# A change to a kernel

A Trainium2 kernel in raw Bass. Each change is traced through the code before it is run; then its result is given, and at the end why.

## The kernel

This version passes the check below. Parts that the changes do not touch are left out, as marked.

~~~python
from contextlib import ExitStack
import numpy as np
import concourse.bass as bass
from concourse import mybir
F32 = mybir.dt.float32
F32R = mybir.dt.float32r
BF16 = mybir.dt.bfloat16
I32 = mybir.dt.int32
ALU = mybir.AluOpType
ACT = mybir.ActivationFunctionType
AX_X = mybir.AxisListType.X
ds = bass.ds
P = 128
GROUP = 512
TPQ = GROUP // P
QPI = 4
STEP = 4
RING = 4
EPS = 1e-5
def upto(i, per, j):
# ... lines 21 to 26 stand in the diff
              W1_s, W1_v, W2_s, W2_v, Wq, Wk, Wv, Wo, bo, Ins_tk, gate_w, expert_w, expert_b, gamma_w, beta_w,
              rmod_w, out):
    N, D = x.shape
    E, R = edge_attr_20.shape
    C = W_in2f_s.shape[0]
    KD = D // P
    NB = 10
    NT = N // NB
# ... lines 35 to 45 stand in the diff
    SPARE = NCOL - FULL
    REC = 4 * C + 8
    COLS = RING * STEP
    STEPS = -(-RC1 // STEP)
    LOOPED = STEPS * STEP
    MSG = 8 * C
    Y0 = float(1.0 / np.sqrt(4.0 * np.pi))
    assert NB * NT == N and NT <= P and C == P and RC1 <= LOOPED <= NCOL and REM % 32 == 0 and OUT == D
    rec_dram = nc.dram_tensor("edge_records", [NCOL * P, REC], F32, kind="Internal").ap()
    SLOTS = (2 * N + X8 * (P - 1)) // P
    REGION = NB * P
    xs_dram = nc.dram_tensor("expert_inputs", [X8 * REGION + 2 * NB * (P - NT), D], F32, kind="Internal").ap()
# ... lines 58 to 60 left out
    with ctx:
        def sb(name, shape, dt=F32):
            return ctx.enter_context(nc.sbuf_tensor(name, shape, dt))
        def sem(name):
            return ctx.enter_context(nc.semaphore(name))
        def sems(name, n):
            return [sem(f"{name}{k}") for k in range(n)]
        PS = ctx.enter_context(nc.psum_tensor("PS", [P, 8, 512], F32))
        X = sb("X", [P, NB, D])
        ident = sb("ident", [P, P])
        iota_f = sb("iota_f", [P, P])
        ones = sb("ones", [P, 320])
# ... lines 73 to 78 left out
        small = sb("small", [P, 640])
# ... lines 80 to 84 left out
        stats = small[:, 48:108].rearrange("p (t s) -> p t s", s=6)
        aggr = small[:, 108:128].rearrange("p (t s) -> p t s", s=2)
        mxq, mxk = small[:, 128:136], small[:, 136:144]
        smq, smk = small[:, 144:152], small[:, 152:160]
# ... lines 89 to 107 stand in the diff
        r2_words = 16384
        r1_words = 27840
        r2_base = nc.sbuf_base
        RR = sb("RR", [P, r2_words + r1_words])
        R2, R1 = RR[:, 0:r2_words], RR[:, r2_words:r2_words + r1_words]
        at = [0]
# ... lines 114 to 121 left out
        CHUNK = 8
        CHUNKS = -(-STEPS // CHUNK)
        Fe = r2(2 * CHUNK * STEP * R).rearrange("p (h c r) -> p h c r", h=2, r=R)
        at[0] = -(-at[0] // 8) * 8
# ... lines 126 to 137 left out
        def rounded(name, word, shape, base=r1_base):
# ... lines 139 to 154 left out
        c1 = Carve(2 * D)
# ... lines 156 to 166 left out
        c1 = Carve(2 * D + COLS * REC + COLS + 4 * 512 + 2 * P)
        empty = c1(REC)
        blank = empty[:, 0:D]
        sorted_at = c1.at
        rcut = c1(RC1)
        srci = c1(RC1).bitcast(I32)
        srcf, bkt, rnk, tA, tB = [c1(RC1) for _ in range(5)]
# ... lines 174 to 180 stand in the diff
        c1.at = acc_at
        vn_at = c1.at
        VN = c1(NB * D).rearrange("p (t n) -> p t n", t=NB)
        kn_at = c1.at
# ... lines 185 to 196 left out
        gamT = c1(KD * X8).rearrange("p (k e) -> p k e", k=KD)
        rmod = c1(KD * X8).rearrange("p (k e) -> p k e", k=KD)
        BSL = 2
        bslot = [R1[:, vn_at + n * KD * D:vn_at + (n + 1) * KD * D].rearrange("p (k n) -> p k n", k=KD)
# ... lines 201 to 207 stand in the diff
        wf2_low = rounded("wf2_low", D, [P, 4, C])
        c2 = Carve(2 * D)
        ST = c2(COLS * REC).rearrange("p (s r) -> p s r", r=REC)
        idxst = c2(COLS).bitcast(I32)
# ... lines 212 to 221 left out
        block_mask = [R1[:, w:w + RC1] for w in mask_at]
        RBS, GBS, MBS, OHS, PSS = 6, 5, 2, 3, 4
# ... lines 224 to 231 left out
        OH = below(OHS * TPQ * P).rearrange("p (s t n) -> p s t n", s=OHS, t=TPQ)
        MB = below(MBS * TPQ * MROWS * C).rearrange("p (s t k n) -> p s t k n", s=MBS, t=TPQ, k=MROWS)
        def record_slot(q):
            return RB[:, (q + 4) % RBS, 0:tiles_in(q)]
# ... lines 236 to 249 left out
        XGS, YBS = 4, 4
# ... lines 251 to 289 left out
        c4.at = -(-c4.at // 8) * 8
# ... lines 291 to 307 left out
        def beta_round(e):
            return len([b for b in range(e) if beta_slot(b) == beta_slot(e)])
# ... lines 310 to 316 stand in the diff
            return 16 * sum(tiles_in(u) for u in range(q % GBS, q + 1, GBS))
        def all_gathers(k):
            return 16 * sum(tiles_in(u) for u in range(k, GROUPS, GBS))
        consts = sem("constants_ready")
        pool_step = sem("pool_step")
        dve_step = sem("dve_step")
# ... lines 323 to 336 left out
        q_norm, k_norm, v_ready = sem("q_normal"), sem("k_normal"), sem("v_ready")
        qT_psum, qT_ready = sem("qT_psum"), sem("qT_ready")
# ... lines 339 to 344 stand in the diff
        mo_psum, mo_ready = sem("context_wo_psum"), sem("context_wo_ready")
        y_psum, mix_added = sem("mix_psum"), sem("mix_added")
# ... lines 347 to 360 left out
        scattered = sems("step_scattered", RING)
        indirect_turn = sem("indirect_turn")
        rec_in = sems("record_in", RBS)
# ... lines 364 to 368 left out
        summed, flushed = sem("tile_summed"), sem("group_added")
# ... lines 370 to 386 left out
        comb_ready, combT_psum, combT_ready = sem("combine_ready"), sem("combineT_psum"), sem("combineT_ready")
        bias_psum, bias_added = sem("expert_bias_psum"), sem("expert_bias_added")
# ... lines 389 to 395 stand in the diff
        eo_psum, yb_ready = sem("expert_psum"), sem("expert_rows_ready")
        y_out = [(beta_in[k], 16 * len([e for e in range(X8) if beta_slot(e) == k])) for k in range(BSL)]
        y_out += [(x_in[k], 32) for k in range(YBS - BSL)]
        YGS = RING + 1
# ... lines 400 to 415 left out
        TILE_STEP, PER = 3, 6
        CTX_STEP = TILE_STEP + PER * NB - 1
        WO_STEP = CTX_STEP + 2
        BETA_PER = 2
        early = 4
        beta_step = [CTX_STEP - PER * (early - n) for n in range(early)]
# ... lines 422 to 431 stand in the diff
        def w_bank(m, j):
            return 3 + (m * STEP + j) % 3
        def exists(i, c):
            return not isinstance(i, int) or RING * i + c < STEPS
        def columns_of(i, c):
            first = (i * RING + c) * STEP
            return slice(first, first + STEP) if isinstance(i, int) else ds(first, STEP)
        @block.sync
        def _(sp):
            xv = x.rearrange("(t p) d -> p t d", p=NT)
            def load_x(ts, s):
                for rows in row_parts:
                    sp.dma_start(X[rows, ts, :], xv[rows, ts, :]).then_inc(s, 16)
            def load_projection(dest, wt, s):
                sp.dma_start(dest[:, 0, :], wt[0:C, :]).then_inc(s, 16)
                sp.dma_start(dest[:, 1:KD, :], wt[C:D, :].rearrange("(c i) n -> c i n", i=3)).then_inc(s, 16)
            def load_features(k):
                first = k * CHUNK * STEP
                n = min(CHUNK * STEP, FULL - first)
                rows = edge_attr_20[0:P * FULL, :].rearrange("(p c) r -> p c r", p=P)
                sp.dma_start(Fe[:, k % 2, 0:n, :], rows[:, first:first + n, :]).then_inc(f_in[k % 2], 16)
                if k == CHUNKS - 1:
                    sp.dma_start(Fe[0:REM, k % 2, n, :], edge_attr_20[P * FULL:E, :]).then_inc(f_in[k % 2], 16)
            def blank_region(e):
                rows = xs_dram[e * REGION:(e + 1) * REGION, :].rearrange("(p c) d -> p c d", p=P)
                sp.dma_start(rows, blank.unsqueeze(1).to_broadcast([P, NB, D])).then_inc(regions_blank, 16)
# ... lines 458 to 484 left out
            sp.dma_start(bo_b, bo.rearrange("(o n) -> o n", o=1).to_broadcast([P, D])).then_inc(bo_in, 16)
# ... lines 486 to 506 left out
            for c in range(RING):
                sp.wait_ge(scattered[c], landed(c))
# ... lines 509 to 516 stand in the diff
                    sp.wait_ge(g_ready, q - RBS + 1)
                    sp.wait_ge(pc_ready, tiles(q - RBS + 1))
                    sp.wait_ge(d_ready, q - RBS + 1)
# ... lines 520 to 528 stand in the diff
            sp.wait_ge(b_ready, GROUPS)
            sp.wait_ge(summed, NCOL)
# ... lines 531 to 535 left out
            def load_slot(n):
                if n >= XGS:
                    sp.wait_ge(xg_psum, n - XGS + 1)
                sp.dma_start(XG[:, n % XGS, :], xs_dram[n * REGION:n * REGION + P, :]).then_inc(slot_in(n)[0], 16)
# ... lines 540 to 547 left out
            for t in range(NB):
                sp.wait_ge(final, 2 * (t + 1))
                for rows in row_parts:
                    sp.dma_start(out[t * NT:(t + 1) * NT, :][rows, :], X[rows, t, :]).then_inc(o_out, 16)
# ... lines 552 to 555 left out
        def _(pool):
            steps = [0]
            def step(ins):
                steps[0] += 1
                ins.then_inc(pool_step, 1)
                pool.wait_ge(pool_step, steps[0])
# ... lines 562 to 568 left out
            g.dma_start(rraw[0:REM, FULL, :], edge_attr_3[P * FULL:E, :]).then_inc(edge_in, 16)
            for dest, values in ((srci, src), (dsti, dst)):
                v = values.rearrange("(n o) -> n o", o=1)
                g.dma_start(dest[:, 0:FULL], values[0:P * FULL].rearrange("(p c) -> p c", p=P)).then_inc(edge_in, 16)
                g.dma_start(dest[0:REM, FULL:RC1], v[P * FULL:E, :]).then_inc(edge_in, 16)
            step(g.memset(ones[:, :], 1.0))
            step(g.memset(ident[:, :], 0.0))
            step(g.affine_select(out=ident[:, :], in_=ident[:, :], compare_op=ALU.not_equal, fill=1.0, base=0,
                                 pattern=[[-1, P]], channel_multiplier=1))
            step(g.affine_select(out=ltri[:, :], in_=ones[:, 0:P], compare_op=ALU.is_gt, fill=0.0, base=0,
                                 pattern=[[1, P]], channel_multiplier=-1))
            g.iota(iota_f[:, :], pattern=[[1, P]], base=0, channel_multiplier=0,
                   allow_small_or_imprecise_dtypes=True).then_inc(consts, 1)
            g.memset(meta[:, :, :], 0.0)
            g.iota(kd[:, :], pattern=[[P, SPARE]], base=-REM, channel_multiplier=1,
                   allow_small_or_imprecise_dtypes=True).then_inc(consts, 1)
# ... lines 585 to 587 left out
            g.dma_start(rcut[:, 0:FULL], edge_weight[0:P * FULL].rearrange("(p c) -> p c", p=P)).then_inc(rcut_in, 16)
# ... lines 589 to 606 left out
            g.affine_select(out=two_rows, in_=ones[:, 0:P], compare_op=ALU.is_gt, fill=0.0, base=2, pattern=[[0, P]],
# ... lines 608 to 614 stand in the diff
            pool.wait_ge(wf_in, 16 * 7)
# ... lines 616 to 622 left out
            g.tensor_scalar(b2f[:, 0:C], b2f[:, 0:C], float(np.sqrt(3.0)), None, ALU.mult).then_inc(w_ordered, 1)
# ... lines 624 to 626 left out
            g.tensor_tensor(b2f, b2f, b2scr, ALU.subtract).then_inc(w_ordered, 1)
# ... lines 628 to 630 left out
            def spare_record(c):
                g.indirect_dma_start(out=rec_dram, out_offset=bass.IndirectOffsetOnAxis(ap=posi[:, c:c + 1], axis=0),
                                     in_=empty, in_offset=None).then_inc(empty_scattered, 16)
            def scatter(i, c):
                for j in range(c * STEP, (c + 1) * STEP):
                    if j % STEP == 0:
                        pool.wait_ge(w_act, upto(i, RING, c))
                    else:
                        pool.wait_ge(w_dve, upto(i, RING * (STEP - 1), c * (STEP - 1) + j % STEP - 1))
                    pool.wait_ge(staged, upto(i, RING, c))
                    pool.sem_inc(indirect_turn, 1)
                    place = bass.IndirectOffsetOnAxis(ap=idxst[:, j:j + 1], axis=0)
                    g.indirect_dma_start(out=rec_dram, out_offset=place,
# ... lines 644 to 654 stand in the diff
                step(g.tensor_tensor(pd, passed[:, :, 0], passed[:, :, 1], ALU.add))
                step(g.tensor_tensor(pd, pd, kd, ALU.add))
                step(g.tensor_copy(posi[REM:P, FULL:RC1], pd[REM:P, 0:1]))
                g.tensor_copy(posi[:, RC1:NCOL], pd[:, 1:SPARE]).then_inc(places_ready, 1)
# ... lines 659 to 672 stand in the diff
                pool.sem_inc(indirect_turn, 1)
                for t in range(tiles_in(q)):
                    idx = record_slot(q)[:, t, 4 * C + 4:4 * C + 5].bitcast(I32)
# ... lines 676 to 678 left out
            def fill_tables():
                for k in range(2):
                    g.iota(xrow[:, k, :], pattern=[[P - NT, NB]], base=X8 * REGION + k * NB * (P - NT) - NT,
                           channel_multiplier=1)
                    g.iota(yrow[:, k, :], pattern=[[0, NB]], base=0, channel_multiplier=0)
                g.iota(own0, pattern=[[P, X8]], base=0, channel_multiplier=0, allow_small_or_imprecise_dtypes=True)
                g.iota(region0, pattern=[[REGION, X8]], base=0, channel_multiplier=0,
                       allow_small_or_imprecise_dtypes=True)
                g.iota(slot_no, pattern=[[1, MORE]], base=0, channel_multiplier=0,
                       allow_small_or_imprecise_dtypes=True)
                g.iota(slot_pos, pattern=[[0, MORE]], base=0, channel_multiplier=1,
                       allow_small_or_imprecise_dtypes=True)
                g.memset(cum[0:NT, 0, :], 0.0).then_inc(tables, 1)
            def dispatch(t):
                pool.wait_ge(rows_ready, [b for b, (t0, n) in enumerate(batches) if t0 <= t < t0 + n][0] + 1)
# ... lines 694 to 705 left out
            for n in range(X8, SLOTS):
                pool.wait_ge(xg_psum, n - XGS + 1)
# ... lines 708 to 721 left out
        def _(act):
# ... lines 723 to 755 left out
            def stage_f(m):
# ... lines 757 to 762 left out
                first = m % CHUNK * STEP
# ... lines 764 to 933 left out
            act.wait_ge(summed, NCOL)
# ... lines 935 to 972 left out
        def _(dve):
            v = nc.vector
            steps = [0]
            def step(ins):
                steps[0] += 1
                ins.then_inc(dve_step, 1)
                dve.wait_ge(dve_step, steps[0])
# ... lines 980 to 994 left out
            def normal(t):
                if t >= XNS:
                    dve.wait_ge(xT_psum, t - XNS + 1)
                v.tensor_scalar(XN[0:NT, t % XNS, :], X[0:NT, t, :], mean[0:NT, t:t + 1], rstd[0:NT, t:t + 1],
                                ALU.subtract if t < 2 else ALU.add, ALU.mult).then_inc(xn_ready, 1)
# ... lines 1000 to 1013 left out
            def count_block(t):
                mask = block_mask[t]
                step(v.tensor_scalar(mask, bkt, float(t), None, ALU.is_equal))
                step(v.tensor_tensor_scan(tB, ones[:, 0:RC1], mask, 0.0, ALU.mult, ALU.add))
                v.tensor_copy(cnt[:, t:t + 1], tB[:, RC1 - 1:RC1]).then_inc(counts_ready, 1)
                step(v.tensor_tensor(tC, mask, tB, ALU.mult))
# ... lines 1020 to 1070 stand in the diff
                    dve.wait_ge(qT_psum, t)
                src3 = PS[0:NT, bank, :].rearrange("p (h d) -> p h d", h=HEADS)
                step(v.reduce_max(mx[0:NT, :], src3, AX_X))
# ... lines 1074 to 1083 left out
            def stage_f_low(i, c):
                m = i * RING + c
                dve.wait_ge(f_high, m + 1)
                first = m % CHUNK * STEP
                v.tensor_tensor(feature_halves(m)[:, :, :, 32:32 + R], twice(Fe[:, m // CHUNK % 2, first:first + STEP, :]),
                                feature_halves(m)[:, :, :, 0:R].bitcast(F32), ALU.subtract).then_inc(f_staged, 1)
# ... lines 1090 to 1123 left out
            step(v.tensor_copy(meta[:, 0:RC1, 5], rcut))
            block_bases()
# ... lines 1126 to 1132 stand in the diff
                v.tensor_copy(ST[:, c * STEP:(c + 1) * STEP, 4 * C:REC], meta[:, cols, :])
                v.tensor_copy(idxst[:, c * STEP:(c + 1) * STEP], posi[:, cols]).then_inc(staged, 1)
            def hidden(i, c):
                m = i * RING + c
# ... lines 1137 to 1143 left out
            def low(i, c):
# ... lines 1145 to 1147 left out
                if real((m - 1) * STEP):
                    dve.wait_ge(w_psum, (m - 1) * STEP)
                v.tensor_tensor(h_low[:, h, :], hT[:, h, :], h_high[:, h, :].bitcast(F32), ALU.subtract)\
                    .then_inc(hl_ready, 1)
            def column(i, c, j):
                m = i * RING + c
                dve.wait_ge(w_psum, m * STEP + j + 1)
# ... lines 1155 to 1174 left out
            def router_parts():
# ... lines 1176 to 1179 left out
                v.tensor_copy(mi_bc, mi.unsqueeze(2).to_broadcast([P, KD, P])).then_inc(z_ready, 1)
# ... lines 1181 to 1187 left out
            def add_mix(n):
                dve.wait_ge(y_psum, n + 1)
                v.tensor_tensor(X[0:NT, MIX[n], :], X[0:NT, MIX[n], :], PS[0:NT, 6 + n % 2, :], ALU.add)\
                    .then_inc(mix_added, 1)
# ... lines 1192 to 1204 left out
            def expert_rows():
                dve.wait_ge(beta_psum, X8)
# ... lines 1207 to 1224 stand in the diff
            def filters(m):
                i, c = divmod(m, RING)
                t, r = divmod(m - TILE_STEP, PER)
                if m == 1:
# ... lines 1229 to 1236 stand in the diff
                if exists(i, c + 2):
                    hidden(i, c + 2)
# ... lines 1239 to 1256 left out
                if m in beta_step:
                    beta_parts(beta_step.index(m))
                if WO_STEP <= m < WO_STEP + KD:
                    context_bias(m - WO_STEP)
# ... lines 1261 to 1267 stand in the diff
            low(0, 0)
            stage_f_low(0, 4)
# ... lines 1270 to 1272 left out
                dve.wait_ge(tab_out[s], 32 * (NB // 2))
            for m in range(STEPS):
# ... lines 1275 to 1281 stand in the diff
                                record_slot(q)[:, :, 0:2 * C].rearrange("p t (k n) -> p k t n", k=2),
                                gb[:, :, 1, :].unsqueeze(1).to_broadcast([P, 2, n, C]), ALU.mult).then_inc(g_ready, 1)
            def onehot_of(q, t):
                if t >= tiles_in(q):
                    return
                if q >= OHS and t == 0:
                    dve.wait_ge(summed, tiles(q - OHS + 1))
# ... lines 1289 to 1291 left out
            def dot_first(q):
                p = message_slot(q)
                dve.wait_ge(pc_ready, tiles(q + 1))
# ... lines 1295 to 1304 left out
            def message_b(q):
                m = message_slot(q)
                dve.wait_ge(dot_sum, 2 * q + 2)
                if q >= MBS:
# ... lines 1309 to 1321 stand in the diff
            zero_sums(0)
            for n in range(NB):
# ... lines 1324 to 1329 left out
                if n == 4:
                    for c in range(RING):
                        dve.wait_ge(scattered[c], landed(c))
                    dve.wait_ge(empty_scattered, 16 * (NCOL - LOOPED))
# ... lines 1334 to 1348 left out
            for q in range(2, GROUPS + 3):
                new, old = q < GROUPS, q <= GROUPS
                if new:
                    scalar_parts(q)
                    onehot_of(q, 0)
# ... lines 1354 to 1360 stand in the diff
                    onehot_of(q, 1)
                if old:
# ... lines 1363 to 1374 left out
            def add_gnn(t):
# ... lines 1376 to 1379 left out
                v.tensor_tensor(xi, xi, gnn[:, C:D].rearrange("p (i c) -> p c i", i=3), ALU.add).then_inc(x1_ready, 1)
# ... lines 1381 to 1393 left out
            def choose(b):
                t0, n = batches[b]
                ts = slice(t0, t0 + n)
                dve.wait_ge(logit_read, t0 + n)
# ... lines 1398 to 1422 left out
            def places(b):
                t0, n = batches[b]
# ... lines 1425 to 1543 left out
        def _(pe):
            te = nc.tensor
# ... lines 1546 to 1641 left out
            def mix(n):
# ... lines 1643 to 1645 left out
                if n >= 2:
                    pe.wait_ge(mix_added, n - 1)
# ... lines 1648 to 1673 left out
            te.matmul(PS[:, 3, :], ones2[:, :], b2hl[:, :], start=True, stop=True).then_inc(b2_psum, 1)
# ... lines 1675 to 1684 left out
            def layer2(i, c, j):
# ... lines 1686 to 1689 left out
                if column >= 0 and column % STEP == 0:
                    pe.wait_ge(w_act, column // STEP + 1)
                elif column >= 0:
                    pe.wait_ge(w_dve, column // STEP * (STEP - 1) + column % STEP)
# ... lines 1694 to 1741 left out
            pe.wait_ge(h_ready, STEPS)
            pe.wait_ge(fT_ready, STEPS)
# ... lines 1744 to 1766 stand in the diff
                if t >= 2:
# ... lines 1768 to 1770 left out
                if t - 4 in PLACED:
                    pe.wait_ge(rows_ready, PLACED.index(t - 4) + 1)
# ... lines 1773 to 1815 left out
            def earlier_choices(b):
                t0, n = batches[b]
# ... lines 1818 to 1821 left out
                chosen, passed = [x[0:NT, t0:t0 + n, :].rearrange("p t e -> p (t e)") for x in (sel, cum)]
                te.matmul(PS[0:NT, place_bank[b], 0:n * X8], ltri[0:NT, 0:NT], chosen, start=True, stop=False)
                te.matmul(PS[0:NT, place_bank[b], 0:n * X8], ones[0:NT, 0:NT], passed, start=False, stop=True)\
                    .then_inc(place_psum, 1)
                if b == len(batches) - 1:
# ... lines 1827 to 1833 stand in the diff
            for t in range(NODE_STEPS):
# ... lines 1835 to 1854 left out
            def slot_product(n):
                if n < X8:
                    word = n * KD * OUT
                    pe.wait_ge(we_split_l, n + 1)
                else:
                    pe.wait_ge(slots_ready, 1)
                    word = pe.value_load(slot_word[0:1, n - X8:n - X8 + 1], min_val=0, max_val=(X8 - 1) * KD * OUT)
# ... lines 1862 to 1895 left out
def kernel(**inputs):
# ... lines 1897 to 1900 left out
    for name in _INS:
        a = np.ascontiguousarray(inputs[name])
        arrays[f"in_{name}"] = a
        args.append(nc.dram_tensor(f"in_{name}", a.shape, mybir.dt.from_np(a.dtype), kind="ExternalInput").ap())
    shape = tuple(np.shape(inputs["x"]))
    args.append(nc.dram_tensor("out_0", shape, F32, kind="ExternalOutput").ap())
    gps_layer(nc, *args)
    return run_bass_kernel_spmd(nc, [arrays], core_ids=[0]).results[0]["out_0"]
~~~

## The check

Each version is built for the chip and then run in the instruction-level simulator with its race detector on. The run must end, and the outputs must be finite and agree with the reference within bounds. A version can fail by a data race, a semaphore race, a deadlock, NaN or inf, wrong values, a read of memory that it has not written, or a refusal by the build. The simulator fills memory that was never written with NaN and refuses most reads of bytes that still belong to an earlier tile. The race detector takes semaphore waits and drains, with what follows from them, as order. Queue order serves between TensorE's matmuls and transposes, except in the row-tile case below; on another engine it does not order a compute instruction's write after an earlier compute instruction's read, whatever the distance. It also counts as data races, when nothing orders them, two engines on one PSUM bank and 32-partition quadrant, reads included; two matmuls from different row tiles of one tiling mode into one bank and quadrant; and two Pool instructions in which different Q7 cores both read or both write the same 16 partitions, the cores being counted from each operand's start partition. A wait on an engine's compute instruction covers its earlier compute instructions. Most reads of SBUF or PSUM bytes last written under another tensor's name are refused, padding included.

## Change 1, to the kernel above

~~~diff
--- before.py
+++ after.py
@@ -21,6 +21,42 @@
     return i * per + (j + 1)
 def whole(i, s, n):
     return i * (QPI * n) + (s + 1) * n
+def run_counts(tiles, blocks, sizes):
+    left, counts = tiles, []
+    for size in sizes:
+        counts.append((left - blocks * (size - 1)) // size)
+        left -= counts[-1] * size
+    assert left == 0 and min(counts) >= blocks
+    return counts
+def run_order(sizes, counts):
+    large, middle, quad = [[(level, j) for j in range(counts[level])] for level in range(3)]
+    pairs, singles = [[(level, j) for j in range(counts[level])] for level in (3, 4)]
+    mixed = []
+    while pairs or singles:
+        group, room = [], TPQ
+        if pairs:
+            group.append(pairs.pop(0))
+            room -= 2
+        while room and len(singles) * 2 > len(pairs) * 2 and singles:
+            group.append(singles.pop(0))
+            room -= 1
+        while room >= 2 and pairs:
+            group.append(pairs.pop(0))
+            room -= 2
+        mixed.append(group)
+    order = []
+    def whole_run(run):
+        order.extend([(run, at, TPQ)] for at in range(0, sizes[run[0]], TPQ))
+    while large or middle or quad or mixed:
+        if large:
+            whole_run(large.pop(0))
+        if mixed:
+            order.append([(run, 0, sizes[run[0]]) for run in mixed.pop(0)])
+        if middle:
+            whole_run(middle.pop(0))
+        if quad:
+            whole_run(quad.pop(0))
+    return order
 def real(count):
     return not isinstance(count, int) or count >= 1
 def gps_layer(nc, x, src, dst, edge_attr_20, edge_attr_3, edge_weight, W_in2f_s, W_in2f_v, Wf1, bf1, Wf2, bf2,
@@ -35,11 +71,15 @@
     HEADS, DH = 8, 64
     X8, OUT = expert_w.shape[0], expert_w.shape[2]
     NI = Ins_tk.shape[1]
-    HALF = GROUP // 2
-    PAIRS = NB
-    QUADS = -(-((E + NB * (HALF - 1)) // HALF - PAIRS) // 2)
-    GROUPS = QUADS + PAIRS
-    NCOL = QUADS * TPQ + PAIRS * TPQ // 2
+    NCOL = (E + NB * (P - 1)) // P
+    SIZES = (16, 8, 4, 2, 1)
+    LEVELS = len(SIZES)
+    RUNS_OF = run_counts(NCOL, NB, SIZES)
+    MAXRUNS = max(RUNS_OF)
+    SCHEDULE = run_order(SIZES, RUNS_OF)
+    RUN = [piece[0] for group in SCHEDULE for piece in group]
+    RUN = [r for n, r in enumerate(RUN) if r not in RUN[:n]]
+    RUNS, GROUPS = len(RUN), len(SCHEDULE)
     FULL = E // P
     REM = E - FULL * P
     RC1 = FULL + 1
@@ -89,19 +129,23 @@
         cnt = small[:, 160:170]
         tot = small[:, 170:180]
         pref = small[:, 180:190]
-        ngf = small[:, 190:200]
-        endg = small[:, 200:210]
-        base = small[:, 210:220]
+        ntile = small[:, 190:200]
+        ustart = small[:, 200:210]
+        cursor = small[:, 210:220]
         off = small[:, 220:230]
         cumt = small[:, 230:240]
         mi = small[:, 266:270]
-        fill, filled, first, cpad = [small[:, 294 + 2 * NB * k:294 + 2 * NB * (k + 1)] for k in range(4)]
-        halves, startq, npair, endp, startp, packed = [small[:, 374 + NB * k:374 + NB * (k + 1)] for k in range(6)]
+        filled, first, cpad, rest, parts, begun = [small[:, 294 + NB * k:294 + NB * (k + 1)] for k in range(6)]
+        ends = small[:, 354:354 + LEVELS * NB].rearrange("p (z b) -> p z b", b=NB)
+        shifts = small[:, 404:404 + LEVELS * NB].rearrange("p (z b) -> p z b", b=NB)
         newton = small[:, 284:294]
         gcol = small[:, 278:279]
         tie = small[:, 468:532].rearrange("p (a b) -> p a b", b=X8)
         ints = sb("ints", [P, 16], I32)
-        goff = sb("goff", [P, GROUPS], I32)
+        places_of = sb("run_places", [P, LEVELS * (NB + 1)]).rearrange("p (z b) -> p z b", b=NB + 1)
+        run_no, run_tile = [sb(name, [P, LEVELS * MAXRUNS]).rearrange("p (z j) -> p z j", j=MAXRUNS)
+                            for name in ("run_numbers", "run_tiles")]
+        run_row, goff = [sb(name, [P, LEVELS * MAXRUNS], I32) for name in ("run_first_rows", "run_sums")]
         half = sb("half", [P, 2])
         eps_col = half[:, 1:2]
         bb = sb("bb", [P, D])
@@ -174,7 +218,8 @@
         listed_at = c1.at
         tC, tD = [c1(RC1) for _ in range(2)]
         kd, pd = c1(SPARE), c1(SPARE)
-        passed = c1(SPARE * 2 * NB).rearrange("p (c b) -> p c b", b=2 * NB)
+        passed = c1(SPARE * NB).rearrange("p (c b) -> p c b", b=NB)
+        c1(max(0, listed_at + 2 * D - c1.at))
         WK = c1(KD * D).rearrange("p (k n) -> p k n", k=KD)
         wo = WK
         assert c1.at <= acc_at
@@ -201,7 +246,9 @@
                  for n in range(BSL)]
         assert BSL * KD <= NB
         bsum_at = [sorted_at, sorted_at + D, sorted_at + 2 * D, listed_at, listed_at + D, mi_at, mi_at + D, mi_at + 2 * D]
-        assert sorted_at + 3 * D <= sorted_at + 5 * RC1 and listed_at + 2 * D <= listed_at + 2 * RC1 + 2 * SPARE * (NB + 1)
+        assert sorted_at + 3 * D <= sorted_at + 5 * RC1 and LEVELS * MAXRUNS * NB <= 2 * RC1
+        run_cmp = R1[:, listed_at - 2 * RC1:listed_at - 2 * RC1 + LEVELS * MAXRUNS * NB]\
+            .rearrange("p (z j b) -> p z j b", z=LEVELS, j=MAXRUNS)
         bsum = [R1[:, w:w + D] for w in bsum_at]
         acc = R1[:, acc_at:r1_words]
         wf2_high = rounded("wf2_high", 0, [P, 4, C])
@@ -310,7 +357,17 @@
         def landed(c):
             return 16 * STEP * len(range(c, STEPS, RING))
         def tiles_in(q):
-            return TPQ if q < QUADS else TPQ // 2
+            return sum(n for _, _, n in SCHEDULE[q])
+        def table_entry(run):
+            return run[0] * MAXRUNS + run[1]
+        def run_of_tile(q):
+            return [(RUN.index(run), at + t) for run, at, n in SCHEDULE[q] for t in range(n)]
+        def runs_ending(q):
+            return [RUN.index(run) for run, at, n in SCHEDULE[q] if at + n == SIZES[run[0]]]
+        def records(q):
+            return 16 * sum(len(SCHEDULE[u]) for u in range(q % RBS, q + 1, RBS))
+        def all_records(k):
+            return 16 * sum(len(SCHEDULE[u]) for u in range(k, GROUPS, RBS))
         def tiles(q):
             return sum(tiles_in(u) for u in range(q))
         def gathers(q):
@@ -339,6 +396,7 @@
         counts_ready, counts_psum = sem("counts_ready"), sem("counts_psum")
         counts_read, places_ready = sem("counts_read"), sem("spare_places_ready")
         spare_bases = sem("spare_bases_ready")
+        runs_ready = sem("run_tables_ready")
         moments, squares = sem("row_means"), sem("row_squares")
         empty_ready, empty_scattered = sem("empty_record_ready"), sem("empty_scattered")
         ctx_psum, ctx_ready = sem("context_psum"), sem("context_added")
@@ -389,7 +447,7 @@
         def slot_in(n):
             k = n % XGS
             if n < X8:
-                return rec_in[k], 16 * (len(range(k, GROUPS, RBS)) + n // XGS + 1)
+                return rec_in[k], all_records(k) + 16 * (n // XGS + 1)
             return gathered[k], all_gathers(k) + 16 * len(range(X8 + k, n + 1, XGS))
         xg_psum, xs_ready = sem("slot_rowsT_psum"), sem("slot_rowsT_ready")
         xl_ready = sem("slot_rowsT_low_ready")
@@ -422,10 +480,9 @@
         beta_step += list(range(CTX_STEP, CTX_STEP + X8 * KD // BETA_PER - early))
         unit_step = [max(beta_step[(e + 1) * KD // BETA_PER - 1] + 2, CTX_STEP + 2 + e) for e in range(X8)]
         BB_STEP = unit_step[-1] + 1
-        GOFF_STEP = WO_STEP + 1
-        SPARE_FIRST = 9
-        spare_step = [10 * (n + 1) for n in range(NCOL - LOOPED - SPARE_FIRST)]
-        assert spare_step[-1] < STEPS
+        LEVEL_STEP = [TILE_STEP + PER * (z + 1) - 1 for z in range(LEVELS)]
+        TABLE_STEP = LEVEL_STEP[-1] + PER
+        assert FULL // STEP == STEPS - 1
         ZERO_PARTS = NB
         assert BB_STEP < STEPS and WO_STEP + KD < BB_STEP
         SHIFT_SLOT, COMB_SLOT = X8, X8 + 4
@@ -509,8 +566,7 @@
             sp.wait_ge(empty_scattered, 16 * (NCOL - LOOPED))
             sp.wait_ge(router_ready, 1)
             sp.wait_ge(regions_blank, 16 * X8)
-            quad_rows, pair_rows = [r.rearrange("(g p t) r -> g p (t r)", p=P, t=n) for r, n in
-                                    ((rec_dram[0:QUADS * GROUP, :], TPQ), (rec_dram[QUADS * GROUP:, :], TPQ // 2))]
+            sp.wait_ge(runs_ready, 1)
             for q in range(GROUPS):
                 if q >= RBS:
                     sp.wait_ge(onehot, tiles(q - RBS + 1))
@@ -520,9 +576,14 @@
                     sp.wait_ge(b_ready, q - RBS + 1)
                 if q == LATE_RECORDS:
                     sp.wait_ge(y_psum, NB)
-                rows = quad_rows[q] if q < QUADS else pair_rows[q - QUADS]
-                sp.dma_start(record_slot(q).rearrange("p t r -> p (t r)"), rows)\
-                    .then_inc(rec_in[q % RBS], 16)
+                t0 = 0
+                for run, at, n in SCHEDULE[q]:
+                    c = table_entry(run)
+                    row = sp.value_load(run_row[0:1, c:c + 1], min_val=0, max_val=(NCOL - SIZES[run[0]]) * P)
+                    rows = rec_dram[ds(row + at * P, n * P), :].rearrange("(p t) r -> p (t r)", t=n)
+                    sp.dma_start(record_slot(q)[:, t0:t0 + n].rearrange("p t r -> p (t r)"), rows)\
+                        .then_inc(rec_in[q % RBS], 16)
+                    t0 += n
             sp.wait_ge(onehot, NCOL)
             sp.wait_ge(d_ready, GROUPS)
             sp.wait_ge(pc_ready, NCOL)
@@ -608,7 +669,12 @@
                             channel_multiplier=-1)
             g.affine_select(out=tie, in_=ones[:, 0:X8 * X8].rearrange("p (a b) -> p a b", b=X8), compare_op=ALU.is_gt,
                             fill=0.0, base=0, pattern=[[1, X8], [-1, X8]], channel_multiplier=0)
-            g.iota(goff[:, :], pattern=[[1, GROUPS]], base=0, channel_multiplier=0)
+            g.iota(run_no, pattern=[[0, LEVELS], [1, MAXRUNS]], base=0, channel_multiplier=0,
+                   allow_small_or_imprecise_dtypes=True)
+            for z, size in enumerate(SIZES):
+                g.iota(run_tile[:, z, :], pattern=[[size, MAXRUNS]], base=0, channel_multiplier=0,
+                       allow_small_or_imprecise_dtypes=True)
+                g.memset(places_of[:, z, NB:NB + 1], float(NCOL - RUNS_OF[z] * size))
             g.memset(ctxT[:, :, :].rearrange("p k n -> p (k n)"), 0.0).then_inc(consts, 1)
             g.memset(empty, 0.0).then_inc(empty_ready, 1)
             pool.wait_ge(b2_in, 16)
@@ -644,11 +710,10 @@
                                          in_=ST[:, j, :], in_offset=None).then_inc(scattered[c], 16)
             def spare_places():
                 pool.wait_ge(spare_bases, 1)
-                step(g.tensor_tensor(passed, kd.unsqueeze(2).to_broadcast([P, SPARE, 2 * NB]),
-                                     cpad.unsqueeze(1).to_broadcast([P, SPARE, 2 * NB]), ALU.subtract))
+                step(g.tensor_tensor(passed, kd.unsqueeze(2).to_broadcast([P, SPARE, NB]),
+                                     cpad.unsqueeze(1).to_broadcast([P, SPARE, NB]), ALU.subtract))
                 step(g.tensor_scalar(passed, passed, 0.0, 1.0, ALU.max, ALU.min))
-                step(g.tensor_tensor(passed, passed, fill.unsqueeze(1).to_broadcast([P, SPARE, 2 * NB]), ALU.mult))
-                step(g.tensor_tensor(passed[:, :, 0:NB], passed[:, :, 0:NB], passed[:, :, NB:2 * NB], ALU.add))
+                step(g.tensor_tensor(passed, passed, tot.unsqueeze(1).to_broadcast([P, SPARE, NB]), ALU.mult))
                 step(g.tensor_tensor(passed[:, :, 0:4], passed[:, :, 0:4], passed[:, :, 4:8], ALU.add))
                 step(g.tensor_tensor(passed[:, :, 0:2], passed[:, :, 0:2], passed[:, :, 2:4], ALU.add))
                 step(g.tensor_tensor(passed[:, :, 0:2], passed[:, :, 0:2], passed[:, :, 8:10], ALU.add))
@@ -659,14 +724,12 @@
                 pool.wait_ge(places_ready, 1)
             spare_places()
             pool.wait_ge(empty_ready, 1)
-            for n in range(SPARE_FIRST):
+            for n in range(NCOL - LOOPED):
                 spare_record(LOOPED + n)
             for m in range(STEPS):
                 scatter(m // RING, m % RING)
-                if m in spare_step:
-                    spare_record(LOOPED + SPARE_FIRST + spare_step.index(m))
             for q in range(GROUPS):
-                pool.wait_ge(rec_in[q % RBS], 16 * (q // RBS + 1))
+                pool.wait_ge(rec_in[q % RBS], records(q))
                 if q >= GBS:
                     pool.wait_ge(pc_ready, tiles(q - GBS + 1))
                     pool.wait_ge(summed, tiles(q - GBS + 1))
@@ -1020,51 +1083,56 @@
                 step(v.tensor_tensor(rnk, rnk, tC, ALU.add))
             def block_bases():
                 dve.wait_ge(counts_psum, 1)
-                step(v.tensor_copy(pref, PS[:, 7, 0:NB]))
+                step(v.tensor_scalar(pref, PS[:, 7, 0:NB], -1.0, None, ALU.add))
                 v.tensor_copy(tot, PS[:, 7, NB:2 * NB]).then_inc(counts_read, 1)
                 dve.wait_ge(counts_read, 1)
-                step(v.tensor_scalar(ints[:, 0:NB], tot, float(HALF - 1), None, ALU.add))
-                step(v.tensor_scalar(ints[:, 0:NB], ints[:, 0:NB], HALF.bit_length() - 1, None, ALU.arith_shift_right))
-                step(v.tensor_copy(halves, ints[:, 0:NB]))
-                step(v.tensor_scalar(ints[:, 0:NB], ints[:, 0:NB], 1, None, ALU.arith_shift_right))
-                step(v.tensor_copy(ngf, ints[:, 0:NB]))
-                step(v.tensor_tensor_scan(endg, ones[:, 0:NB], ngf, 0.0, ALU.mult, ALU.add))
-                step(v.tensor_tensor(startq, endg, ngf, ALU.subtract))
-                v.tensor_scalar(startq, startq, float(QUADS), None, ALU.min)
-                step(v.tensor_scalar(endg, endg, float(QUADS), None, ALU.min))
-                step(v.tensor_tensor(ngf, endg, startq, ALU.subtract))
-                step(v.scalar_tensor_tensor(npair, ngf, -2.0, halves, ALU.mult, ALU.add))
-                step(v.tensor_tensor_scan(endp, ones[:, 0:NB], npair, 0.0, ALU.mult, ALU.add))
-                step(v.tensor_tensor(startp, endp, npair, ALU.subtract))
-                v.scalar_tensor_tensor(packed, startp, float(P), endg, ALU.mult, ALU.add)
-                v.tensor_scalar(first[:, 0:NB], startq, float(GROUP), None, ALU.mult)
-                v.tensor_scalar(first[:, NB:2 * NB], startp, float(HALF), float(QUADS * GROUP), ALU.mult, ALU.add)
-                step(v.scalar_tensor_tensor(fill[:, 0:NB], ngf, float(GROUP), tot, ALU.mult, ALU.min))
-                v.scalar_tensor_tensor(off, pref, -1.0, first[:, 0:NB], ALU.add, ALU.add)
-                step(v.tensor_tensor(fill[:, NB:2 * NB], tot, fill[:, 0:NB], ALU.subtract))
-                step(v.tensor_tensor_scan(filled, ones[:, 0:2 * NB], fill, 0.0, ALU.mult, ALU.add))
+                step(v.tensor_scalar(ints[:, 0:NB], tot, float(P - 1), None, ALU.add))
+                step(v.tensor_scalar(ints[:, 0:NB], ints[:, 0:NB], P.bit_length() - 1, None, ALU.arith_shift_right))
+                step(v.tensor_copy(ntile, ints[:, 0:NB]))
+                step(v.tensor_tensor_scan(ustart, ones[:, 0:NB], ntile, 0.0, ALU.mult, ALU.add))
+                v.tensor_tensor_scan(filled, ones[:, 0:NB], tot, 0.0, ALU.mult, ALU.add)
+                step(v.tensor_tensor(ustart, ustart, ntile, ALU.subtract))
+                step(v.scalar_tensor_tensor(off, ustart, float(P), pref, ALU.mult, ALU.add))
+                v.scalar_tensor_tensor(first, ustart, float(P), tot, ALU.mult, ALU.add)
+                v.tensor_copy(rest, ntile)
+                v.tensor_copy(cursor, ustart)
                 step(v.tensor_tensor(cpad, first, filled, ALU.subtract))
-                v.scalar_tensor_tensor(cpad, cpad, -1.0, fill, ALU.add, ALU.add).then_inc(spare_bases, 1)
+                v.tensor_scalar(cpad, cpad, -1.0, None, ALU.add).then_inc(spare_bases, 1)
             def places_in_blocks():
                 for b in range(NB):
-                    if b:
-                        step(v.scalar_tensor_tensor(srcf, block_mask[b], packed[:, b:b + 1], srcf, ALU.mult, ALU.add))
-                    else:
-                        step(v.tensor_scalar(srcf, block_mask[b], packed[:, b:b + 1], None, ALU.mult))
-                for b in range(NB):
                     step(v.scalar_tensor_tensor(rnk, block_mask[b], off[:, b:b + 1], rnk, ALU.mult, ALU.add))
-            def pair_places():
-                step(v.tensor_copy(srci, srcf))
-                step(v.tensor_scalar(srci, srci, P.bit_length() - 1, None, ALU.arith_shift_right))
-                step(v.tensor_copy(tB, srci))
-                step(v.scalar_tensor_tensor(srcf, tB, -float(P), srcf, ALU.mult, ALU.add))
-                v.scalar_tensor_tensor(tA, srcf, float(GROUP), rnk, ALU.mult, ALU.is_le)
-                step(v.scalar_tensor_tensor(tB, srcf, -2.0, tB, ALU.mult, ALU.add))
-                step(v.tensor_scalar(tB, tB, float(HALF), float(QUADS * GROUP), ALU.mult, ALU.add))
-                step(v.tensor_tensor(tB, tB, tA, ALU.mult))
-                step(v.tensor_tensor(rnk, rnk, tB, ALU.add))
                 v.tensor_copy(posi[:, 0:FULL], rnk[:, 0:FULL])
                 step(v.tensor_copy(posi[0:REM, FULL:RC1], rnk[0:REM, FULL:RC1]))
+            def run_level(z):
+                cap, size = float(RUNS_OF[z]), float(SIZES[z])
+                if size > 1:
+                    step(v.tensor_scalar(parts, rest, 1.0 / size, -(size - 1.0) / (2.0 * size), ALU.mult, ALU.add))
+                    step(v.tensor_scalar(parts, parts, 1.5 * 2.0 ** 23, None, ALU.add))
+                    step(v.tensor_scalar(parts, parts, -1.5 * 2.0 ** 23, None, ALU.add))
+                else:
+                    step(v.tensor_copy(parts, rest))
+                step(v.tensor_tensor_scan(ends[:, z, :], ones[:, 0:NB], parts, 0.0, ALU.mult, ALU.add))
+                step(v.tensor_tensor(begun, ends[:, z, :], parts, ALU.subtract))
+                v.tensor_scalar(begun, begun, cap, None, ALU.min)
+                step(v.tensor_scalar(ends[:, z, :], ends[:, z, :], cap, None, ALU.min))
+                v.scalar_tensor_tensor(places_of[:, z, 0:NB], begun, -size, cursor, ALU.mult, ALU.add)
+                step(v.tensor_tensor(parts, ends[:, z, :], begun, ALU.subtract))
+                v.scalar_tensor_tensor(cursor, parts, size, cursor, ALU.mult, ALU.add)
+                step(v.scalar_tensor_tensor(rest, parts, -size, rest, ALU.mult, ALU.add))
+            def run_tables():
+                every = [P, LEVELS, MAXRUNS, NB]
+                v.tensor_tensor(shifts, places_of[:, :, 1:NB + 1], places_of[:, :, 0:NB], ALU.subtract)
+                step(v.tensor_tensor(run_cmp, run_no.unsqueeze(3).to_broadcast(every),
+                                     ends.unsqueeze(2).to_broadcast(every), ALU.is_ge))
+                v.tensor_tensor(run_tile, run_tile, places_of[:, :, 0:1].to_broadcast([P, LEVELS, MAXRUNS]), ALU.add)
+                step(v.reduce_sum(run_no, run_cmp, AX_X))
+                step(v.tensor_tensor(run_cmp, run_cmp, shifts.unsqueeze(2).to_broadcast(every), ALU.mult))
+                step(v.tensor_scalar(goff[:, :], run_no.rearrange("p z j -> p (z j)"), float(NB - 1), float(MSG), ALU.min,
+                                     ALU.mult))
+                step(v.reduce_sum(run_no, run_cmp, AX_X))
+                step(v.tensor_tensor(run_tile, run_tile, run_no, ALU.add))
+                v.tensor_scalar(run_row[:, :], run_tile.rearrange("p z j -> p (z j)"), float(P), None, ALU.mult)\
+                    .then_inc(runs_ready, 1)
             def shift(bank, dst, mx, psum_ready, t, signal):
                 dve.wait_ge(psum_ready, t + 1)
                 if bank == 6 and t:
@@ -1126,7 +1194,7 @@
             places_in_blocks()
             def stage(i, c):
                 cols = columns_of(i, c)
-                if (i, c) == (0, 0):
+                if i * RING + c == STEPS - 1:
                     dve.wait_ge(places_ready, 1)
                 if real(i):
                     dve.wait_ge(scattered[c], i * (16 * STEP))
@@ -1207,18 +1275,6 @@
                 v.scalar_tensor_tensor(bb[0:X8, :], be_row, gcol[0:X8, :], PS[0:X8, 7, :], ALU.mult, ALU.add)\
                     .then_inc(router_ready, 1)
                 dve.wait_ge(router_ready, 1)
-            def group_offsets():
-                step(v.tensor_copy(tA[:, 0:GROUPS], goff[:, :]))
-                step(v.tensor_scalar(tB[:, 0:QUADS], tA[:, 0:QUADS], endg[:, 0:1], None, ALU.is_ge))
-                for b in range(1, NB - 1):
-                    step(v.scalar_tensor_tensor(tB[:, 0:QUADS], tA[:, 0:QUADS], endg[:, b:b + 1], tB[:, 0:QUADS],
-                                                ALU.is_ge, ALU.add))
-                step(v.tensor_scalar(tA[:, QUADS:GROUPS], tA[:, QUADS:GROUPS], -float(QUADS), None, ALU.add))
-                step(v.tensor_scalar(tB[:, QUADS:GROUPS], tA[:, QUADS:GROUPS], endp[:, 0:1], None, ALU.is_ge))
-                for b in range(1, NB - 1):
-                    step(v.scalar_tensor_tensor(tB[:, QUADS:GROUPS], tA[:, QUADS:GROUPS], endp[:, b:b + 1],
-                                                tB[:, QUADS:GROUPS], ALU.is_ge, ALU.add))
-                step(v.tensor_scalar(goff[:, :], tB[:, 0:GROUPS], float(MSG), None, ALU.mult))
             def zero_sums(n):
                 words = NB * MSG // ZERO_PARTS
                 v.memset(acc[:, n * words:(n + 1) * words], 0.0).then_inc(acc_zero, 1)
@@ -1229,8 +1285,10 @@
                     router_parts()
                 elif m == 2:
                     router_rows()
-                elif m == GOFF_STEP:
-                    group_offsets()
+                elif m in LEVEL_STEP:
+                    run_level(LEVEL_STEP.index(m))
+                elif m == TABLE_STEP:
+                    run_tables()
                 elif m == BB_STEP:
                     expert_rows()
                 stage(i, c)
@@ -1261,7 +1319,6 @@
                 column(i, c, 3)
             stage_f_low(0, 2)
             hidden(0, 0)
-            pair_places()
             hidden(0, 1)
             stage_f_low(0, 3)
             dve.wait_ge(b2_ready, 1)
@@ -1275,7 +1332,7 @@
                 filters(m)
             def scalar_parts(q):
                 n = tiles_in(q)
-                dve.wait_ge(rec_in[q % RBS], 16 * (q // RBS + 1))
+                dve.wait_ge(rec_in[q % RBS], records(q))
                 dve.wait_ge(gathered[q % GBS], gathers(q))
                 gb = GB[:, q % GBS, 0:n]
                 v.tensor_tensor(gb[:, :, 0:2, :].rearrange("p t k n -> p k t n"),
@@ -1309,13 +1366,14 @@
                     dve.wait_ge(summed, tiles(q - MBS + 1))
                 v.tensor_tensor(m[:, :, 3, :], m[:, :, 4, :], record_slot(q)[:, :, 3 * C:4 * C], ALU.mult)\
                     .then_inc(b_ready, 1)
-            def flush(q):
-                word = dve.value_load(goff[0:1, q:q + 1], min_val=0, max_val=(NB - 1) * MSG)
+            def flush(r, q):
+                c = table_entry(RUN[r])
+                word = dve.value_load(goff[0:1, c:c + 1], min_val=0, max_val=(NB - 1) * MSG)
                 dve.wait_ge(summed, tiles(q + 1))
-                if q:
-                    dve.wait_ge(flushed, q)
+                if r:
+                    dve.wait_ge(flushed, r)
                 dst_ap = acc[0:NT, ds(word, MSG)]
-                b = 2 * (q % PSS)
+                b = 2 * (r % PSS)
                 v.tensor_tensor(dst_ap, dst_ap, PS[0:NT, b:b + 2, :].rearrange("p b n -> p (b n)"), ALU.add)\
                     .then_inc(flushed, 1)
             mixing_weights()
@@ -1354,7 +1412,8 @@
                 if old:
                     dot_first(q - 1)
                 if q >= 3:
-                    flush(q - 3)
+                    for r in runs_ending(q - 3):
+                        flush(r, q - 3)
                 if old:
                     dot_second(q - 1)
                 if new:
@@ -1744,23 +1803,22 @@
             pe.wait_ge(w_act, STEPS)
             pe.wait_ge(w_dve, STEPS * (STEP - 1))
             def sums(q):
-                b = 2 * (q % PSS)
-                n = tiles_in(q)
+                runs = run_of_tile(q)
                 pe.wait_ge(onehot, tiles(q + 1))
                 pe.wait_ge(d_ready, q + 1)
-                if q >= PSS:
-                    pe.wait_ge(flushed, q - PSS + 1)
-                elif q == PSS - 1:
-                    pe.wait_ge(mix_added, NB)
-                for t in range(n):
-                    te.matmul(PS[0:NT, b, :], OH[:, q % OHS, t, 0:NT],
+                for t, (r, n) in enumerate(runs):
+                    if n == 0 and r >= PSS:
+                        pe.wait_ge(flushed, r - PSS + 1)
+                    elif n == 0 and r == PSS - 1:
+                        pe.wait_ge(mix_added, NB)
+                    te.matmul(PS[0:NT, 2 * (r % PSS), :], OH[:, q % OHS, t, 0:NT],
                               GB[:, q % GBS, t, 1:5, :].rearrange("p k n -> p (k n)"),
-                              start=(t == 0), stop=(t == n - 1))
+                              start=(n == 0), stop=(n == SIZES[RUN[r][0]] - 1))
                 pe.wait_ge(b_ready, q + 1)
-                for t in range(n):
-                    te.matmul(PS[0:NT, b + 1, :], OH[:, q % OHS, t, 0:NT],
+                for t, (r, n) in enumerate(runs):
+                    te.matmul(PS[0:NT, 2 * (r % PSS) + 1, :], OH[:, q % OHS, t, 0:NT],
                               message_slot(q)[:, t, 0:4, :].rearrange("p k n -> p (k n)"),
-                              start=(t == 0), stop=(t == n - 1)).then_inc(summed, 1)
+                              start=(n == 0), stop=(n == SIZES[RUN[r][0]] - 1)).then_inc(summed, 1)
             for q in range(GROUPS):
                 sums(q)
             def transpose_sums(t):
@@ -1827,7 +1885,7 @@
                     pe.wait_ge(xT_copied, NB)
                     te.matmul(PS[:, total_bank, 0:X8], ones[0:NT, 0:P], cum[0:NT, NB, :], start=True, stop=True)\
                         .then_inc(total_psum, 1)
-            pe.wait_ge(flushed, GROUPS)
+            pe.wait_ge(flushed, RUNS)
             transpose_sums(0)
             transpose_sums(1)
             first_mixing(0)
~~~

### Trace

1. Hunks in order.
- `run_counts` and `run_order` are new build-time helpers.
- `NCOL`, `SIZES`, `RUNS_OF`, `SCHEDULE`, `RUNS` and `GROUPS` replace quads and pairs.
- The `small` slices are renamed. New tensors are `run_places`, `run_numbers`, `run_tiles`, `run_first_rows` and `run_sums`.
- `passed` is halved and padding is added before `WK`. `run_cmp` overlays R1.
- `tiles_in`, `records` and `all_records` change, and a semaphore `runs_ready` is added. `slot_in`, `LEVEL_STEP` and `TABLE_STEP` follow.
- SP reads `run_row` for record loads, with two loads in a mixed group.
- Pool gets new iotas, memsets and `spare_places`, and issues all spare records first.
- DVE gets a new `block_bases`, `run_level` and `run_tables`. The `places_ready` wait moves, and `flush(r, q)` is per run.
- PE `sums` accumulates per run in banks `2*(r%PSS)` and the next one.

2. Do the counts close? E is not printed, so E=40000 is taken as an example: FULL=312, REM=64, RC1=313, STEPS=79, LOOPED=316, NCOL=41270//128=322. The counts are 10 (162 left), 11 (74), 11 (30), 10 (10) and 10. All are at least 10 and the remainder is 0. MAXRUNS=11, and 5*11*10=550 <= 626. FULL//4=78=STEPS-1. The mixed groups are a pair plus a single, ten of three tiles. GROUPS=40+22+11+10=83 and RUNS=52.

3. Do the spare places form a permutation? `first` is ustart*128+tot and `filled` is the running total, so `cpad` is the number of holes before block b. After the -1, `max 0, min 1` gives 1 exactly when k>=holes. Multiplying by `tot` and summing 0:4+4:8, 0:2+2:4, 0:2+8:10, then 0+1 covers ten blocks. Values are consistent.

4. `run_level(0)`: rest=16k+j gives k+j/16-0.46875, which the 1.5*2^23 addition rounds to k for j=0..15. For size 2 the offset is -0.25, also right. The caps clip a prefix sum. If the floors do not reach the cap, surplus run j starts at `NCOL-(RUNS_OF-j)*size` through `places_of[:, z, NB]`. Total surplus capacity is NCOL minus the real tiles, so the tiles read there are blank; `min NB-1` gives a valid block. All real tiles are covered, since each count leaves at least 10*(size-1) for lower levels. The largest row equals the `max_val` limit.

5. `run_level` order on DVE: `begun` min is unwaited, then `step(... ends ...)` waits on a later instruction before `places_of` reads `begun`. `places_of` reads `cursor`; `step(parts)` waits before `cursor` is rewritten, and `step(rest)` covers that write. `run_tables`: `shifts` is covered by the step on `run_cmp`; `run_no` and `run_cmp` are rewritten only after stepped reads. `run_tile` is covered likewise. These chains are closed.

6. `block_bases` with the same question. `step(ustart scan)`, then an unwaited `filled`, then `step(ustart - ntile)`, which covers `filled`. `step(off)` follows. Then:
`v.scalar_tensor_tensor(first, ustart, float(P), tot, ...)`
`v.tensor_copy(rest, ntile)`
`v.tensor_copy(cursor, ustart)`
`step(v.tensor_tensor(cpad, first, filled, ALU.subtract))`
Is `first` waited for? The last `dve_step` wait precedes the write. None of these three carries an increment, and the wait inside this step comes after the `cpad` instruction. So `first`, small[:,304:314], is written and read on DVE with no semaphore between. The VectorE page of the Trainium skill says the pipeline flush does not make a same-engine read-after-write safe. It also measures that one intervening DVE op removes the stale read on silicon, and two stand here. The check takes waits and drains as order and grants queue order to TensorE alone; it names write-after-read explicitly as unaided by distance. Whether it credits distance for a read after a write is not stated. The values would be right; the ordering is not established.

7. Is that pattern present in the removed code? There, `first` was followed by `step(fill...)` before `off` read it, and `startq` min by `step(endg)` before `ngf`. Each printed dependent read there had a wait between. The new spot departs from that.

8. `places_ready` moves to m=STEPS-1. Steps before it read `posi` columns below 312, written by DVE with a step; columns 312..315 include Pool's writes and are read at m=78 after the wait. `beta_parts` starts at m=38 and may later write over `passed`; by m=4 DVE waits `scattered[0]` >= 64, whose DMAs Pool issued after its own `places_ready` wait. That orders the reuse.

9. `run_cmp` starts at tA (5*RC1=1565 past `sorted_at`), beyond bsum's 1536. The padding puts WK at `listed_at`+1024. `shifts` ends at 454, below `tie` at 468; the remaining `small` slices are left out.

10. SP: the group 4 loads put two DMAs on `rec_in[4]`, and `records(4)`=32 needs both. Group 10 is loaded after the consumers' releases. `slot_in` continues from `all_records(k)`. Any `rec_in` wait of ACT is left out. `runs_ready` comes from m=38 and precedes SP's `value_load`.

11. PE: run 0 covers groups 0..3 in banks 0,1 with start only at n==0; run 1 (pair) uses 2,3, run 2 uses 4,5, and run 3 at group 5 waits `mix_added` 10 before banks 6,7. Run 4 waits flushed>=1. DVE flushes run 0 at its iteration 6, needing groups 0..3 summed, all earlier than run 4's group 7. The final group 82 is flushed at iteration 85. No cycle appears, and `flushed` reaches 52=RUNS.

12. The arithmetic, tables, banks and waits otherwise hold. The one open spot is the unwaited read of `first`. It lies on every schedule and comes early, before the scatter. A detector that accepts only waits and drains on DVE would report it, so the forecast is a data race; a pass remains possible if two intervening instructions are credited.

Verdict before the run: it fails with a data race (chance of passing: 42 in 100).

### Result

The version failed with a data race.

~~~text
RaceCondition: Single-core race (core 0)
READ(small) without proper synchronization with prior op WRITE(small) which is DVE instruction #96, but this READ is only synchronized with DVE instructions through #95.
Prior Instruction I-9219 : DVE TensorScalarPtr wait:S[dve_step]>=63 out=[dt.float32@small_set+304:[[640, 128], [1, 10]]] in=[dt.float32@small_set+200:[[640, 128], [1, 10]], 128, dt.float32@small_set+170:[[640, 128], [1, 10]]] op0=AluOpType.mult reverse0=False op1=AluOpType.add reverse1=False apply_transpose=False is_tensor_scalar_addr=False is_scalar_tensor_tensor=True is_tensor_tensor_scan=False negate_second_output=False 
Current Instruction I-9222 : DVE TensorTensor out=[dt.float32@small_set+314:[[640, 128], [1, 10]]] in=[dt.float32@small_set+304:[[640, 128], [1, 10]], dt.float32@small_set+294:[[640, 128], [1, 10]]] op=AluOpType.subtract  update:S[dve_step]++1
~~~

## Trying a fix

Step 6 found it: I-9219, DVE #96, is the write of `first` at small+304, and I-9222 is the `cpad` subtract, ordered only through #95. Its `dve_step` increment follows the read. The repair needs a wait between them; a step on the `cursor` copy covers `first`.

~~~diff
--- before.py
+++ after.py
@@ -1096,5 +1096,5 @@
                 v.scalar_tensor_tensor(first, ustart, float(P), tot, ALU.mult, ALU.add)
                 v.tensor_copy(rest, ntile)
-                v.tensor_copy(cursor, ustart)
+                step(v.tensor_copy(cursor, ustart))
                 step(v.tensor_tensor(cpad, first, filled, ALU.subtract))
                 v.tensor_scalar(cpad, cpad, -1.0, None, ALU.add).then_inc(spare_bases, 1)
~~~

A wait on the `cursor` copy covers DVE's earlier `first` and `rest` writes, so `cpad` reads ordered bytes. The increment and its wait are both counted by `step`, so no total changes by hand and no cycle arises. The other printed chains in `run_level` and `run_tables` are stepped. What remains is a second fault behind the first, in left-out slices, overlays or the new record loads; a pass is the likelier outcome. Chance of passing: 77 in 100.

The patched version passed the check.

The run confirms that the step on `cursor` removes the race on `first`, with the run tables, the mixed groups and all other lines of the change kept; the patched version was not run on a chip. It cures the fault with a real completion wait. It adds one wait before `cpad` and changes no instruction's operands. No other printed place needs mending.

## Why change 1 failed

The rule comes from the check text and the message: on VectorE only semaphore waits and drains order accesses, and the distance between two instructions does not. Before the change, the bare writes of `first` were covered by `step(v.scalar_tensor_tensor(fill[:, 0:NB], ...))`, whose wait came ahead of `cpad`.

On a chip, the VectorE page warns that the pipeline flush alone does not make a same-engine read-after-write safe. It also measured that one intervening DVE op removes the stale read, and two stand here. On that measurement the chip is probably unharmed and only the checker objects (not run).

The trace in hindsight. Step 6 decided it, by asking which wait lies between the write of `first` and the `cpad` read; steps 5 and 7 hold as well.

Recounted for the assumed E=40000: 322 tiles, run counts 10, 11, 11, 10 and 10, 83 groups, 52 runs, and ten mixed groups of three tiles. The `beta_step` start and `TABLE_STEP` are both 38. All agree with the trace.

The result settles step 6's open doubt: two intervening DVE instructions earn no credit for a read after a write. The other waits, banks and tables, mixed groups included, pass unchanged in the patched version. E itself was a guess, and step 9's remaining `small` slices and step 10's ACT waits rested on left-out lines.

To carry over. When a chain of small VectorE instructions is rewritten with only some wrapped in a waiting helper, find for each bare write the next wait that counts it or a later compute instruction of the same engine, and check that this wait precedes the first read or overwrite of those bytes. A helper that waits after its own instruction does not protect that instruction's operands against earlier bare writes.
